# A change to a kernel

A Trainium2 kernel in raw Bass. Each change is traced through the code before it is run; then its result is given, and at the end why.

## The inputs

From the reference program:

~~~python
kernel_name = 'mk_seq_postln_d2_jaxref_r8_2af678'
~~~

The reference program's inputs, by name, type and shape:

~~~text
L0_attn_u: float32 [8, 256, 256]
L0_attn_Wq: float32 [256, 256]
L0_attn_bq: float32 [256]
L0_attn_Wk: float32 [256, 256]
L0_attn_bk: float32 [256]
L0_attn_Wv: float32 [256, 256]
L0_attn_bv: float32 [256]
L0_attn_convq_w: float32 [256, 1, 3]
L0_attn_convq_b: float32 [256]
L0_attn_convk_w: float32 [256, 1, 3]
L0_attn_convk_b: float32 [256]
L0_attn_ssm_kernel: float32 [256, 256]
L0_attn_D_skip: float32 [256]
L0_attn_Wo: float32 [256, 256]
L0_attn_bo: float32 [256]
L0_ffn_ln1_w: float32 [256]
L0_ffn_ln2_w: float32 [256]
L0_ffn_Wq: float32 [256, 256]
L0_ffn_Wk: float32 [256, 256]
L0_ffn_Wv: float32 [256, 256]
L0_ffn_Wo: float32 [256, 256]
L0_ffn_A: float32 [256, 16]
L0_ffn_B: float32 [16, 1024]
L0_ffn_W_in_base: float32 [1024, 256]
L0_ffn_W_up_base: float32 [1024, 256]
L0_ffn_W_down: float32 [256, 1024]
L1_attn_Wq: float32 [256, 256]
L1_attn_Wk: float32 [256, 256]
L1_attn_Wv: float32 [256, 256]
L1_attn_Wo: float32 [256, 256]
L1_ffn_gate_w: float32 [64, 256]
L1_ffn_experts_w1: float32 [64, 176, 256]
L1_ffn_experts_w2: float32 [64, 256, 176]
L1_ffn_shared_gate_up: float32 [704, 256]
L1_ffn_shared_down: float32 [256, 352]
~~~

## The kernel

This version passes the check below. Parts that the changes do not touch are left out, as marked.

~~~python
from contextlib import ExitStack
import numpy as np
import concourse.bass as bass
from concourse import mybir
P = 128
NB, L, D = 8, 256, 256
KT = D // P
TT = L // P
NT = NB * TT
HEADS, HD = 16, 16
PAIR = 2 * HD
GROUPS = P // PAIR
F_MLP = 1024
FT = F_MLP // P
R_MOD = 16
MOD_SCALE = 0.1
E_N, I_N, TOPK = 64, 176, 6
IH = I_N // 2
SH_I = 2 * I_N
SH_TILES = [(0, 128), (128, 128), (256, SH_I - 256)]
PAIRS = NB * L * TOPK
CHUNKS = E_N + (PAIRS - E_N) // P + 1
STREAMS = 16
STREAM = CHUNKS // STREAMS
QUADS = CHUNKS // 4
# ... lines 26 to 35 stand in the diff
YG = 4
HEAD = 2 * RING
LN_EPS, RMS_EPS = 1e-5, 1e-6
NEG = -1e38
ROUND = 8388608.0
F32, BF16 = mybir.dt.float32, mybir.dt.bfloat16
I32, U32 = mybir.dt.int32, mybir.dt.uint32
ALU = mybir.AluOpType
ACT = mybir.ActivationFunctionType
AX = mybir.AxisListType.X
# ... lines 46 to 52 left out
def constants():
    p = np.arange(P)
    c = np.zeros((P, CST_N), np.float32)
    c[:, 0:128] = np.eye(P)
    c[:, 128:192] = np.arange(E_N)
    c[:, 192:256] = np.arange(E_N) * CAP + P
    for n, groups in enumerate(((0, 4, 6), (1, 5, 7), (2,))):
        c[:, 256 + n] = np.isin(p // R_MOD, groups)
    for k in range(2):
        at = 2 * p + k
        chunk = np.where(at < CHUNKS, at % STREAMS * STREAM + at // STREAMS, CHUNKS)
        begins = (at < STREAMS) | (at >= CHUNKS)
        c[:, 259 + k] = chunk
        c[:, CST["former"] + k] = chunk - 1
        c[:, CST["former"] + 2 + k] = np.where(begins, 0, E_N)
# ... lines 68 to 75 stand in the diff
    b[:, 256:384] = p[:, None] < p[None, :]
    tri = np.where(p[None, :] <= p[:, None], 0, NEG)
    b[:, 384:512] = tri
    t = np.arange(L)[:, None]
    f = np.arange(L)[None, :]
    w = 2 * np.pi * ((t * f) % NFFT) / NFFT
    re, im = np.cos(w), -np.sin(w)
    sign = 1.0 - 2.0 * (np.arange(L) % 2)
# ... lines 84 to 87 left out
    fwd = np.concatenate([re, im_packed, im[:, :P], re_nyq], 1)
    fwd = fwd.reshape(KT, P, 6 * P).transpose(1, 0, 2)
    weight = np.where(np.arange(L) == 0, 1.0, 2.0)[:, None] / NFFT
# ... lines 91 to 93 left out
    inv = np.concatenate([ire, iim], 0).reshape(2 * FREQ_TILES, P, L).transpose(1, 0, 2)
    return {
        "blank": blank, "cst": c, "csb": b.astype(mybir.dt.np(BF16)),
        "fwd": np.ascontiguousarray(fwd, np.float32), "inv": np.ascontiguousarray(inv, np.float32),
    }
def build(nc, d):
    x_rows = nc.dram_tensor("x_rows", (X_ROWS, XW), F32, kind="Internal").ap()
    q_parts = nc.dram_tensor("q_parts", (3, P, KT * L), BF16, kind="Internal").ap()
    k_parts = nc.dram_tensor("k_parts", (5, P, KT * L), BF16, kind="Internal").ap()
    y_rows = nc.dram_tensor("y_rows", (Y_ROWS, D), F32, kind="Internal").ap()
    with ExitStack() as ctx:
# ... lines 105 to 111 left out
        part_of, chunk_no, token_row = cst[:, 256:259], cst[:, 259:261], cst[:, 261:261 + TT]
# ... lines 113 to 115 left out
        masks = [csb[:, 384:512].rearrange("p (o k) -> p o k", o=1).broadcast_to([P, n, P]) for n in (4, 2)]
# ... lines 117 to 120 left out
        bo = sb("bo", [P, D])
# ... lines 122 to 127 left out
        gate_w = sb("gate_w", [P, KT, E_N])
        sh_gu = sb("sh_gu", [P, KT, 2 * SH_I])
        sh_dn = sb("sh_dn", [P, len(SH_TILES), D])
        X = sb("X", [P, NT, D])
        TOPW = sb("TOPW", [P, NT, TOPK])
# ... lines 133 to 153 left out
        part = {n: products[:, 2 * i:2 * i + 2].rearrange("p n f d -> p (n f d)").bitcast(BF16)[:, 0:3 * KT * L]
                .rearrange("p (n k l) -> p n k l", n=3, k=KT) for i, n in enumerate("qk")}
        rest = {"q": z, "k": kvT}
        stack = {n: sb(f"stack_{n}", [P, HEADS // KT, KT, L], BF16) for n in "qk"}
# ... lines 158 to 164 left out
        th, mh = sb("th", [P, L]), mixed
        b_stack, m_stack = sb("b_stack", [P, F_MLP], BF16), sb("m_stack", [P, L], BF16)
        gt, gs = sb("gt", [P, 2, L]), sb("gs", [P, 2, L])
        actT = sb("actT", [P, FT, L])
        b_b, b_rest = (actT[:, n * FT // 2:(n + 1) * FT // 2, :].rearrange("p a b -> p (a b)") for n in range(2))
        b_part = [t[:].rearrange("p a b -> p (a b)").bitcast(BF16)[:, 0:F_MLP] for t in (gt, gs, prob)]
# ... lines 171 to 173 left out
        ones_row = sb("ones_row", [P, L])
        x3_row, x3T = sb("x3_row", [P, TT, XW]), sb("x3T", [P, KT, L])
        x3_copy = sb("x3_copy", [P, TT, XW])
        x3, x3_meta = x3_row[:, :, 0:D], x3_row[:, :, D:XW]
        lg8, nlg = sb("lg8", [P, TT, 8]), sb("nlg", [P, TT])
        ex, top8, top8i = sb("ex", [P, TT, E_N]), sb("top8", [P, TT, 8]), sb("top8i", [P, TT, 8], U32)
        idxf, wsum, wrec = sb("idxf", [P, TT, 8]), sb("wsum", [P, TT]), sb("wrec", [P, TT])
        mk, mkb = sb("mk", [P, TT, E_N]), sb("mkb", [P, TT, E_N], BF16)
        seen = sb("seen", [P, E_N], BF16)
# ... lines 183 to 188 left out
        ce, cb, co, crow = (sb(n, [P, 2]) for n in ("ce", "cb", "co", "crow"))
        ef, ctab, table = sb("ef", [P, 2]), sb("ctab", [P, 6]), gs[0:1].rearrange("p a b -> p (a b)").bitcast(I32)
        scr = h1T[:].rearrange("p a b -> p (a b)")[:, 0:6 * E_N].rearrange("p (n e) -> p n e", n=6)
# ... lines 192 to 206 left out
        xc_row = [t[:, 0, :] for t in ring(STREAMS, P, 1, XW)]
# ... lines 208 to 212 left out
        diag = [stack[n][:].rearrange("p h k l -> p (h k l)").bitcast(F32)[:, t * ON_PE * P:(t + 1) * ON_PE * P]
                .rearrange("p (k c) -> p k c", k=ON_PE) for n in "qk" for t in range(2)]
# ... lines 215 to 217 left out
        S = {n: sem(n) for n in (
            "ld_vec ld_mlp p_spare n_varA n_varB n_varD n_varR n_invA n_invB n_invD n_invR ld_u ld_uT ld_cst ld_a ld_ssm ld_b ld_d set_pool set_dve set_pe set_fold ub "
            "a_q a_k a_v a_q_out a_k_out a_v_out a_qc a_kc a_kv a_kvT a_kvT_out a_X a_pr a_Y a_y a_z a_zq a_o a_r a_x1 "
            "b_xn b_hT b_h1 b_h2 b_xT b_q b_k b_v b_first b_rest b_second b_third st_qw st_kw st_q st_k b_v_out b_s b_max b_exp b_rec b_scaled b_pT b_pT_out b_pv b_mixed "
# ... lines 222 to 224 left out
            "ch_a ch_b ch_d ch_r ch_f r_tot r_tab r_row r_table r_fill "
            "m_w0 m_x0 m_w1 m_x1 m_w2 m_x2 m_w3 m_x3 m_ids ch_m r_spot r_all m_xT m_xT_out m_h m_hs m_y m_y_out m_st0 m_st1 m_st2 m_st3 "
            "f_ld0 f_ld1 f_ld2 f_ld3 f_st0 f_st1   f_diag f_sum f_r f_out n_varF n_invF").split()}
        def need(eng, name, value):
            if isinstance(value, int) and value <= 0:
                return
            eng.wait_ge(S[name], value)
        def first(b):
            return isinstance(b, int) and b == 0
        def alone(eng):
            if eng.engine == nc.vector.engine:
                eng.memset(spare[:, 0:1], 0.0)
            else:
                eng.tensor_tensor(spare[:, 1:2], ones_row[:, 0:1], ones_row[:, 1:2], ALU.mult).then_inc(S["p_spare"], 1)
        class Chain:
            def __init__(self, eng, name, per):
                self.eng, self.name, self.per, self.k, self.b = eng, name, per, 0, 0
            def start(self, b, k=0):
                self.b, self.k = b, k
            def step(self, ins):
                self.k += 1
                ins.then_inc(S[self.name], 1)
            def wait(self):
                self.eng.wait_ge(S[self.name], self.b * self.per + self.k)
            def link(self, ins):
                self.step(ins)
                self.wait()
# ... lines 252 to 262 left out
        def turns(eng, parts):
            def turn(it, order=TURN):
                for name in order:
                    b = it - LAG[STAGE.get(name[0], name[0])]
                    if isinstance(b, int) and not 0 <= b < NB:
# ... lines 268 to 274 left out
            with eng.Fori(3, NB - 1) as it:
                turn(it)
            turn(NB - 1)
            turn(NB, LAST_BUT_ONE)
            turn(NB + 1, LAST)
# ... lines 280 to 289 left out
        def quad_values(eng, c, k, most):
            at = slice(4 * c.no + 2 * P * k, 4 * c.no + 2 * P * k + 4) if isinstance(c.no, int) else bass.ds(c.no * 4 + 2 * P * k, 4)
            return nc.values_load_multi_w_load_instructions(table[0:1, at], engines=(eng.engine,), min_val=0, max_val=most,
                                                            skip_runtime_bounds_check_because="the table was clamped where it was worked out")[1]
        def quad_loop(eng, skewed, begin=0):
            def step(i, off):
                for lag, work in enumerate(skewed):
                    c = Quad(i, off - lag)
                    if work and (not isinstance(c.no, int) or begin <= c.no < QUADS):
                        work(c)
            def body(i):
                for off in range(HEAD, HEAD + RING):
                    step(i, off)
            turns_in_all = (QUADS - HEAD) // RING
            assert HEAD + turns_in_all * RING == QUADS and STREAMS * STREAM == CHUNKS
            for off in range(HEAD):
                step(0, off)
            with eng.Fori(0, turns_in_all) as i:
                body(i)
            for off in range(QUADS, QUADS + len(skewed) - 1):
                step(0, off)
        def tile_loop(eng, skewed):
            def step(i, off):
                for lag, work in enumerate(skewed):
                    c = Tile(i, off - lag)
                    if work and (not isinstance(c.no, int) or 0 <= c.no < NT):
                        work(c)
            for off in range(YG):
                step(0, off)
            with eng.Fori(0, NT // YG - 1) as i:
                for off in range(YG, 2 * YG):
                    step(i, off)
            for off in range(NT, NT + len(skewed) - 1):
                step(0, off)
        def tile_of(t, n):
            return t[:, n, :] if isinstance(n, int) else t[:, bass.ds(n, 1), :].rearrange("p o d -> p (o d)")
# ... lines 326 to 333 left out
            return bank[:, n, :].rearrange("p (a b) -> p a b", a=2)
        @block.sync
        def _(sp):
            sp.dma_start(uT[:], d["uT"][0]).then_inc(S["ld_uT"], 16)
            for n in "qkv":
                sp.dma_start(a_w[n][:], d[f"a_w{n}"]).then_inc(S["ld_a"], 16)
            sp.dma_start(fwd[:], d["fwd"]).then_inc(S["ld_ssm"], 16)
# ... lines 341 to 352 stand in the diff
            sp.dma_start(sh_dn[0:SH_I - 256, 2, :], d["sh_dn"][256:SH_I]).then_inc(S["ld_d"], 16)
            def next_uT(b):
                sp.wait_ge(S["a_v"], b)
                n = slice(b, b + 1) if isinstance(b, int) else bass.ds(b, 1)
                sp.dma_start(uT[:], d["uT"][n].rearrange("o p k l -> p (o k) l")).then_inc(S["ld_uT"], 16)
            def stack_up(b):
                def rows(t, a, z):
                    return t[a:z].rearrange("n (e h) c -> (n e) (h c)", e=HD)
                def value(v):
                    return v if isinstance(v, int) else sp.snap(v)
                last = isinstance(b, int) and b == NB - 1
                following = None if last else value(b + 1)
                queries, keys = value(b * 2 + 1), value(b * 2 + 2)
                left = {"q": value(b * 16 + 16), "k": value(b * 32 + 32)}
                if not last:
                    next_uT(following)
                need(sp, "b_third", queries)
                sp.dma_start(q_parts.rearrange("n p c -> p n c"), part["q"].rearrange("p n k l -> p n (k l)")).then_inc(S["st_qw"], 16)
                need(sp, "b_third", keys)
                for a, n in ((0, 3), (3, 2)):
                    sp.dma_start(k_parts[a:a + n].rearrange("n p c -> p n c"), part["k"][:, 0:n].rearrange("p n k l -> p n (k l)")
                                 ).then_inc(S["st_kw"], 16)
                for n, t, first_parts in (("q", q_parts, (0, 0, 0)), ("k", k_parts, (1, 2, 0))):
                    need(sp, f"st_{n}w", left[n])
                    for j, a in enumerate(first_parts):
                        parts = 3 if j < 2 else 2
                        sp.dma_start(stack[n][j * 3 * HD:(j * 3 + parts) * HD].rearrange("p h k l -> p (h k l)"),
# ... lines 380 to 391 stand in the diff
            sp.wait_ge(S["r_table"], 1)
            def load_rows(c):
                s = c.slot(RING)
                rows = quad_values(sp, c, 1, X_ROWS - P)
                need(sp, "m_xT", 2 * (c.no - (RING - 1)))
                need(sp, "m_ids", c.no - (RING - 1))
                for n, row in enumerate(rows):
                    sp.dma_start(xc_row[4 * s + n], x_rows[bass.ds(row, P), :]).then_inc(S[f"m_x{s}"], 16)
            def load_weights(c):
                s = c.slot(RING)
                experts = quad_values(sp, c, 0, E_N)
                need(sp, "m_y", 2 * (c.no - (RING - 1)))
                for n, e in enumerate(experts):
                    sp.dma_start(w_all[4 * s + n], d["e_w"][bass.ds(e, 1)].rearrange("o p c -> p (o c)"), cond=e < E_N
# ... lines 406 to 411 left out
            sp.wait_ge(S["d_scat"], 16 * TT * TOPK * NB)
            for n in range(2):
                load_rows(Quad(0, n))
            quad_loop(sp, [load], begin=2)
        @block.gpsimd
        def _(pool):
            for t in (q_sb, k_sb):
                pool.memset(t[:, :, 0:2], 0.0)
            pool.memset(v1[:, :, :, HD:PAIR], 0.0)
            pool.memset(ones_row[:], 1.0)
            pool.memset(minus_half[:], -0.5)
# ... lines 423 to 436 stand in the diff
                def part(b):
                    pool.wait_ge(S["b_rec"], b * UNITS + u + 1)
                    p = prob[:, u % PROBS, :].rearrange("p (h k) -> p h k", k=w)
                    r = rec[:, u, 0:n].rearrange("p (h o) -> p h o", o=1).broadcast_to([P, n, w])
                    pool.tensor_tensor(p, p, r, ALU.mult).then_inc(S["b_scaled"], 1)
                return part
            def inverse_root(which):
# ... lines 444 to 448 left out
            def C2v(b):
                for i, n in enumerate("qk"):
                    pool.wait_ge(S["b_second"], b * 2 + i + 1)
                    pool.tensor_tensor(part[n][:, 2], rest[n][:], part[n][:, 1], ALU.subtract).then_inc(S["b_third"], 1)
            def C2h(b):
                pool.wait_ge(S["b_xT"], b + 1)
                need(pool, "b_gu", b * FT)
# ... lines 456 to 461 stand in the diff
            def D6(b):
                if first(b):
                    pool.wait_ge(S["r_fill"], 64)
                    alone(pool)
                pool.wait_ge(S["d_dest"], b + 1)
                need(pool, "d_scat", b * 16 * TT * TOPK)
                if isinstance(b, int) and b == NB - 1:
                    pool.wait_ge(S["p_spare"], NB)
                    alone(pool)
                    for n in range(TT * TOPK):
                        place(x3_row, n)
                else:
                    ones = ones_row[:, 0:1].rearrange("p (t o) -> p t o", o=1).broadcast_to([P, TT, XW])
# ... lines 475 to 485 left out
            def spread(c):
                need(pool, "p_spare", c.no + NB + 1)
# ... lines 488 to 502 left out
        def _(pe):
# ... lines 504 to 522 left out
            def A1(b):
                pe.wait_ge(S["ld_uT"], b * 16 + 16)
                if first(b):
                    pe.wait_ge(S["ld_a"], 48)
                need(pe, "b_v_out", b)
                project(psum(4), a_w["q"], uT).then_inc(S["a_q"], 1)
            def A1b(b):
                need(pe, "b_rest", b * 2)
# ... lines 531 to 533 left out
            def A2(b):
                if first(b):
# ... lines 536 to 557 left out
            def inverse(dh):
                def A4(b):
# ... lines 560 to 566 left out
                    if dh == 1 and first(b):
                        pe.wait_ge(S["ld_b"], 96)
# ... lines 569 to 574 left out
            def A5(b):
                pe.wait_ge(S["a_zq"], b + 1)
                by_token(psum(5), z, a_w["o"]).then_inc(S["a_o"], 1)
                if first(b):
                    pe.wait_ge(S["set_fold"], 2)
                    for dh in range(KT):
                        for et in range(KT):
                            mm = pe.matmul(psum(1, dh * D + et * P, dh * D + (et + 1) * P), b_w["v"][:, et, dh * P:(dh + 1) * P],
# ... lines 583 to 590 stand in the diff
            def C2(b):
                pe.wait_ge(S["b_h1"], b + 1)
                pe.wait_ge(S["a_z"], b + 1)
                project(psum(4), b_w["q"], h1T).then_inc(S["b_q"], 1)
                pe.wait_ge(S["b_xT"], b + 1)
                project(psum(5), b_w["k"], h1T).then_inc(S["b_k"], 1)
            def C2v(b):
                pe.wait_ge(S["b_rest"], b * 2 + 1)
                if first(b):
# ... lines 600 to 653 left out
                pe.wait_ge(S["b_h2"], b + 1)
                for kt in range(KT):
                    pe.matmul(psum(1, L, 2 * L), b_a[:, kt, :], h2T[:, kt, :], start=(kt == 0), stop=(kt == KT - 1))
            def B6b(b):
                pe.wait_ge(S["b_mixed"], b + 1)
                pe.matmul(psum(1, 0, L), gather, mixed[:], start=True, stop=True).then_inc(S["b_mod"], 1)
            def mlp(f):
# ... lines 661 to 666 stand in the diff
                        need(pe, "b_act", b * FT + f - 2)
                    for kt in range(KT):
                        pe.matmul(psum(n, L, 2 * L), w_up[:, kt, cols], h2T[:, kt, :], start=(kt == 0), stop=(kt == KT - 1))
                    for kt in range(KT):
                        pe.matmul(psum(n, 0, L), w_in[:, kt, cols], h2T[:, kt, :], start=(kt == 0), stop=False)
                    if f == 0:
                        pe.wait_ge(S["b_mh"], b + 1)
                    pe.matmul(psum(n, 0, L), b_stack[:, cols], m_stack[:], start=False, stop=True).then_inc(S["b_gu"], 1)
# ... lines 675 to 679 left out
                            pe.wait_ge(S["b_act"], b * FT + f + 1)
                        mm = pe.matmul(psum(1, tt * D, (tt + 1) * D), actT[:, f, tt * P:(tt + 1) * P], w_down[:, f, :],
                                       start=(f == 0), stop=(f == FT - 1))
                mm.then_inc(S["b_dn"], 1)
            def D1(b):
                pe.wait_ge(S["b_x2"], b + 1)
                need(pe, "d_pos", b)
# ... lines 687 to 693 stand in the diff
            def D2x(b):
                project(psum(6), d_w["v"], x2T).then_inc(S["d_v"], 1)
            def D2q(b):
                pe.wait_ge(S["d_k_out"], b + 1)
                project(psum(7), d_w["q"], x2T).then_inc(S["d_q"], 1)
            def D3(b):
                pe.wait_ge(S["d_vh"], b + 1)
# ... lines 701 to 704 left out
            def D4l(b):
                pe.wait_ge(S["d_x3T_out"], b + 1)
                pe.wait_ge(S["d_r"], b + 1)
                for tt in range(TT):
                    for kt in range(KT):
                        mm = pe.matmul(psum(6, tt * E_N, (tt + 1) * E_N), x3T[:, kt, tt * P:(tt + 1) * P], gate_w[:, kt, :],
# ... lines 711 to 742 left out
            def DTa(b):
                pe.wait_ge(S["d_pos"], b + 1)
                pe.wait_ge(S["d_dest"], b + 1)
                pe.matmul(psum(6, 0, E_N), onesb, seen[:], start=True, stop=True).then_inc(S["r_tot"], 1)
            def DTb(b):
                pe.wait_ge(S["r_tab"], 1)
                for j in range(4):
                    mm = pe.matmul(bank[0:1, 0, :].rearrange("o (k c j) -> o k c j", k=2, j=2)[:, j % 2, :, j // 2], ctab[:, j:j + 1], ident,
# ... lines 751 to 806 left out
                need(pe, "f_r", c.no - (YG - 1))
                for k in range(ON_PE):
                    mm = pe.matmul(psum(s, 0, D), diag[s][:, k, :], yg[s][:, k, :], start=(k == 0), stop=(k == ON_PE - 1))
                mm.then_inc(S["f_sum"], 1)
            tile_loop(pe, [add_up])
        @block.scalar
        def _(act):
# ... lines 814 to 826 stand in the diff
                        act.wait_ge(S[f"a_{n}"], b + 1)
                        need(act, used, b)
                        for eh in range(KT):
                            i = act.activation(dst[:, eh, at:at + L], psum(bk, eh * L, (eh + 1) * L), ACT.Identity,
                                               bias=column("b" + n, eh))
                        i.then_inc(S[f"a_{n}_out"], 1)
                return part
# ... lines 834 to 838 left out
            def C1(b):
                act.wait_ge(S["b_hT"], b + 1)
                need(act, "b_v", b)
                for kt in range(KT):
                    i = act.activation(h1T[:, kt, :], psum(5, kt * L, (kt + 1) * L), ACT.Identity, scale=column("ln1", kt))
# ... lines 844 to 846 left out
            def C2(b):
                for n, bk, scale, left in (("q", 4, HD ** -0.5, 16), ("k", 5, 1.0, 32)):
                    act.wait_ge(S[f"b_{n}"], b + 1)
                    need(act, f"st_{n}w", b * left)
                    act.activation(part[n][:, 0], psum3(bk), ACT.Copy, scale=scale).then_inc(S["b_first"], 1)
            def C2v(b):
                for i, n in enumerate("qk"):
                    act.wait_ge(S["b_rest"], b * 2 + i + 1)
# ... lines 855 to 882 left out
            def B6b(b):
                act.wait_ge(S["b_mod"], b + 1)
                need(act, "b_mh", b)
                act.activation(th[:], psum(1, 0, L), ACT.Tanh).then_inc(S["b_tanh"], 1)
# ... lines 887 to 896 left out
            def D2(b):
                act.wait_ge(S["d_k_ps"], b + 1)
                need(act, "d_kv", b)
                act.activation(d_k[:], psum3(7), ACT.Copy, scale=float(D) ** 0.5 / L).then_inc(S["d_k_out"], 1)
# ... lines 901 to 904 left out
            def D4m(b):
                act.wait_ge(S["d_max"], b + 1)
                for tt in range(TT):
                    i = act.activation(ex[:, tt, :], psum(6, tt * E_N, (tt + 1) * E_N), ACT.Exp, bias=nlg[:, tt:tt + 1])
                i.then_inc(S["d_ex"], 1)
            def shared(n):
                w = SH_TILES[n][1]
                def part(b):
                    act.wait_ge(S["d_sg"], b * 3 + n + 1)
                    if n == 0 and first(b):
                        act.wait_ge(S["r_fill"], 64)
# ... lines 916 to 918 left out
            turns(act, {"Z1": biased(("q", q_sb, 2, 4, "a_qc")), "Z1b": biased(("k", k_sb, 2, 5, "a_kc"), ("v", v_sb, 0, 4, "a_kv")),
# ... lines 920 to 929 left out
            def collect(c):
                s = c.slot(YG)
                if first(c.no):
                    act.wait_ge(S["m_y"], 2 * QUADS)
                need(act, "f_r", c.no - (YG - 1))
                rows = (slice(c.no * P * TOPK, (c.no + 1) * P * TOPK) if isinstance(c.no, int)
                        else bass.ds(c.no * P * TOPK, P * TOPK))
                act.dma_start(yg[s], y_rows[rows, :].rearrange("(p k) d -> p k d", k=TOPK)).then_inc(S[f"f_ld{s}"], 16)
                if not isinstance(c.no, int):
                    weigh(c)
            def weigh(c):
                w = tile_of(TOPW, c.no)
                for k in range(ON_PE):
                    i = act.activation(diag[c.slot(YG)][:, k, :], ident, ACT.Identity, scale=w[:, k:k + 1])
                i.then_inc(S["f_diag"], 1)
            out = d["out"].rearrange("b (t p) d -> (b t) p d", p=P)
            def put(c):
                h = c.slot(2)
                act.wait_ge(S["f_out"], c.no + 1)
                n = slice(c.no, c.no + 1) if isinstance(c.no, int) else bass.ds(c.no, 1)
                act.dma_start(out[n].rearrange("o p d -> p (o d)"), outb[h]).then_inc(S[f"f_st{h}"], 16)
            act.wait_ge(S["d_dest"], NB)
# ... lines 952 to 956 left out
            for h in range(2):
                act.wait_ge(S[f"f_st{h}"], 16 * (NT // 2))
        @block.vector
        def _(dve):
            ca, cbn, cd = Chain(dve, "ch_a", 7), Chain(dve, "ch_b", 14), Chain(dve, "ch_d", 25)
# ... lines 962 to 964 left out
            def moments(ch, m, tiles=range(TT)):
# ... lines 966 to 973 left out
                return dve.tensor_scalar(m["v"][:, a:z], m["mv"][:, a:z, 1], LN_EPS, None, ALU.add)
            def scaled(m, outs):
                for t, out in outs.items():
                    i = dve.tensor_scalar(out, m["r"][:, t, :], m["mv"][:, t, 0:1], m["y"][:, t:t + 1], ALU.subtract, ALU.mult)
                return i
            def slot(b, tt):
                n = b * TT + tt
                return X[:, n, :] if isinstance(n, int) else X[:, bass.ds(n, 1), :].rearrange("p o d -> p (o d)")
            def slots(t, b):
                return t[:, b * TT:(b + 1) * TT] if isinstance(b, int) else t[:, bass.ds(b * TT, TT)]
# ... lines 984 to 987 left out
            def conv(n, src, dst):
                def part(b):
# ... lines 990 to 995 left out
                    for eh in range(KT):
                        i = dve.tensor_scalar(dst[:, eh, :], src[:, eh, 2:2 + L], col(f"c{n}w", eh, 3, 2), col(f"c{n}b", eh),
                                              ALU.mult, ALU.add)
                    ca.link(i)
                    for j in (1, 0):
                        for eh in range(KT):
                            i = dve.scalar_tensor_tensor(dst[:, eh, :], src[:, eh, j:j + L], col(f"c{n}w", eh, 3, j),
                                                         dst[:, eh, :], ALU.mult, ALU.add)
# ... lines 1004 to 1012 left out
            def A3(b):
                if first(b):
                    dve.wait_ge(S["set_pe"], 3)
                    for n, t in enumerate((tabA, tabB, tabD)):
                        i = dve.tensor_copy(t[:], psum3(n))
                    i.then_inc(S["set_dve"], 1)
                    dve.wait_ge(S["set_dve"], 1)
                dve.wait_ge(S["a_X"], b * 2 + 2)
                for n, left in (("q", 16), ("k", 32)):
                    need(dve, f"st_{n}w", b * left)
                need(dve, "a_y", b * 2)
# ... lines 1024 to 1040 stand in the diff
                for eh in range(KT):
                    i = dve.scalar_tensor_tensor(kv[:, eh, :], kv[:, eh, :], col("skip", eh), psum(4, eh * L, (eh + 1) * L),
                                                 ALU.mult, ALU.add)
                i.then_inc(S["a_z"], 1)
                dve.wait_ge(S["a_z"], b + 1)
                dve.wait_ge(S["a_qc"], b + 1)
                need(dve, "b_third", b * 2 - 1)
                need(dve, "a_o", b)
                dve.tensor_tensor(z[:], kv[:], qc[:], ALU.mult).then_inc(S["a_zq"], 1)
                if first(b):
                    dve.wait_ge(S["set_fold"], 1)
                    dve.tensor_tensor(woa, psum(1, 0, KT * P).rearrange("p (k r) -> p k r", k=KT),
                                      same_head.rearrange("p (o r) -> p o r", o=1).broadcast_to([P, KT, P]), ALU.mult
# ... lines 1054 to 1061 stand in the diff
                dve.wait_ge(S["a_r"], b + 1)
                moments(ca, m).then_inc(S["n_varA"], 1)
            def A5o(b):
                dve.wait_ge(S["n_invA"], b + 1)
                scaled(nrm["A"], {tt: slot(b, tt) for tt in range(TT)}).then_inc(S["a_x1"], 1)
            def A6(b):
                dve.wait_ge(S["a_x1"], b + 1)
# ... lines 1069 to 1074 left out
                dve.tensor_scalar(nrm["R"]["v"][:], ms[:], RMS_EPS, None, ALU.add).then_inc(S["n_varR"], 1)
            def A6o(b):
                dve.wait_ge(S["n_invR"], b + 1)
                for tt in range(TT):
                    i = dve.tensor_scalar(xn[:, tt, :], slot(b, tt), nrm["R"]["y"][:, tt:tt + 1], None, ALU.mult)
                i.then_inc(S["b_xn"], 1)
            def C1(b):
# ... lines 1082 to 1093 stand in the diff
                    if u == 0:
                        cbn.start(b)
                    if u < UNITS:
                        dve.wait_ge(S["b_s"], b * UNITS + u + 1)
                        need(dve, "b_exp", (b - 1) * UNITS + u + 1)
                        dve.tensor_reduce(nmx[:, u, 0:512 // w], bank[:, u % 2, :].rearrange("p (h k) -> p h k", k=w), AX, ALU.max,
                                          negate=True).then_inc(S["b_max"], 1)
# ... lines 1101 to 1106 left out
            def B6(b):
# ... lines 1108 to 1110 left out
                cbn.step(dve.scalar_tensor_tensor(m_stack[:], th[:], MOD_SCALE, psum(1, L, 2 * L), ALU.mult, ALU.mult))
                cbn.link(dve.scalar_tensor_tensor(mh[lower], th[lower], MOD_SCALE, bank[lower, 1, L:2 * L], ALU.mult, ALU.mult))
                cbn.link(dve.tensor_tensor(mh[lower], mh[lower], m_stack[lower], ALU.subtract))
                cbn.link(dve.tensor_copy(m_stack[lower], mh[lower]))
                dve.tensor_tensor(m_stack[last], mh[last], m_stack[last], ALU.subtract).then_inc(S["b_mh"], 1)
            def mlp(f):
                def part(b):
# ... lines 1118 to 1121 left out
                    cbn.link(dve.scalar_tensor_tensor(gs[:, f % 2, :], gt[:, f % 2, :], 1.0, psum(n, 0, L), ALU.add, ALU.mult))
# ... lines 1123 to 1125 left out
            def B8(b):
                dve.wait_ge(S["b_dn"], b + 1)
                m = nrm["B"]
                for tt in range(TT):
                    i = dve.scalar_tensor_tensor(m["r"][:, tt, :], slot(b, tt), 2.0, psum(1, tt * D, (tt + 1) * D), ALU.mult, ALU.add)
# ... lines 1131 to 1137 left out
            def D2(b):
# ... lines 1139 to 1144 left out
                for eh in range(KT):
                    i = dve.tensor_tensor_scan(d_cs[:, eh, :], ones_row[:], d_kv[:, eh, :], 0.0, ALU.mult, ALU.add)
# ... lines 1147 to 1151 left out
            def D3(b):
# ... lines 1153 to 1155 left out
                dve.tensor_tensor(m["r"][:], psum3(6), x2[:], ALU.add).then_inc(S["d_r"], 1)
# ... lines 1157 to 1163 left out
            def D4m(b):
                dve.wait_ge(S["d_lg"], b + 1)
                alone(dve)
                for tt in range(TT):
                    i = dve.max(lg8[:, tt, :], psum(6, tt * E_N, (tt + 1) * E_N))
# ... lines 1169 to 1181 left out
            def D4k(b):
                for k in range(TOPK):
                    for tt in range(TT):
                        if k == 0:
                            i = dve.tensor_scalar(mk[:, tt, :], iota, idxf[:, tt, 0:1], None, ALU.is_equal)
                        else:
                            dst = mkb if k == TOPK - 1 else mk
                            i = dve.scalar_tensor_tensor(dst[:, tt, :], iota, idxf[:, tt, k:k + 1], mk[:, tt, :], ALU.is_equal, ALU.add)
# ... lines 1190 to 1192 left out
            def D4w(b):
                cd.link(dve.tensor_reduce(wsum[:], top8[:, :, 0:TOPK], AX, ALU.add))
                cd.link(dve.reciprocal(wrec[:], wsum[:]))
                cd.step(dve.tensor_tensor(slots(TOPW, b), top8[:, :, 0:TOPK],
                                          wrec[:].rearrange("p (t o) -> p t o", o=1).broadcast_to([P, TT, TOPK]), ALU.mult))
            def shared(n):
                w = SH_TILES[n][1]
                def part(b):
                    dve.wait_ge(S["d_sgt"], b * 3 + n + 1)
                    cd.link(dve.scalar_tensor_tensor(sgs[0:w, :], sgt[0:w, :], 1.0, bank[0:w, 7, 0:L], ALU.add, ALU.mult))
# ... lines 1203 to 1207 left out
            def D5p(b):
                dve.wait_ge(S["d_rank"], b + 1)
                for tt in range(TT):
                    i = dve.tensor_tensor(pos[:, tt, :], psum(6, 128 + tt * E_N, 192 + tt * E_N), region, ALU.add)
                i.then_inc(S["d_pos"], 1)
                for tt in range(TT):
                    cd.link(dve.tensor_tensor(seen[:], seen[:], mkb[:, tt, :], ALU.add))
            def D5h(b):
# ... lines 1216 to 1220 left out
                cd.link(dve.tensor_reduce(destf[:], hit[:], AX, ALU.add))
                need(dve, "d_copied", b)
                need(dve, "d_scat", b * 16 * TT * TOPK)
                cd.step(dve.tensor_copy(x3_meta[:, :, 1:1 + TOPK], idxf[:, :, 0:TOPK]))
                cd.link(dve.tensor_copy(x3_meta[:, :, 0], token_row))
                cd.step(dve.tensor_scalar(token_row, token_row, float(L * TOPK), None, ALU.add))
                dve.tensor_copy(desti[:].rearrange("p (t k) -> p t k", t=TT), destf[:]).then_inc(S["d_dest"], 1)
            def SD(b):
                dve.wait_ge(S["d_sd"], b + 1)
                for tt in range(TT):
                    i = dve.tensor_tensor(slot(b, tt), psum(7, tt * D, (tt + 1) * D), x3[:, tt, :], ALU.add)
                i.then_inc(S["d_base"], 1)
            cr = Chain(dve, "ch_r", 0)
            def DTa(b):
                dve.wait_ge(S["r_tot"], 1)
                tot = psum(6, 0, E_N)
                cr.link(dve.tensor_scalar(cn, tot, 1.0 / P, (P - 1.0) / P - 0.5 + 0.5 / P / 2, ALU.mult, ALU.add))
                cr.link(dve.tensor_scalar(cn, cn, ROUND, None, ALU.add))
                cr.link(dve.tensor_scalar(cn, cn, -ROUND, None, ALU.add))
                cr.step(dve.scalar_tensor_tensor(pad_e, cn, -float(P), tot, ALU.mult, ALU.add))
                cr.link(dve.tensor_tensor_scan(cum, ones_row[:, 0:E_N], cn, 0.0, ALU.mult, ALU.add))
                for k in range(2):
                    cr.step(dve.scalar_tensor_tensor(scr[:, 0, :], cum, chunk_no[:, k:k + 1], ones_row[:, 0:E_N], ALU.is_le, ALU.mult,
                                                     accum_out=ce[:, k:k + 1]))
                    cr.step(dve.scalar_tensor_tensor(scr[:, 1, :], cum, chunk_no[:, k:k + 1], cn, ALU.is_le, ALU.mult,
                                                     accum_out=cb[:, k:k + 1]))
                    cr.link(dve.scalar_tensor_tensor(scr[:, 2, :], cum, former_no[:, k:k + 1], ones_row[:, 0:E_N], ALU.is_le, ALU.mult,
                                                     accum_out=ef[:, k:k + 1]))
                    cr.link(dve.scalar_tensor_tensor(scr[:, 2, :], iota, ce[:, k:k + 1], pad_e, ALU.is_equal, ALU.mult,
                                                     accum_out=co[:, k:k + 1]))
# ... lines 1251 to 1257 stand in the diff
                cr.link(dve.tensor_tensor(ef[:], ef[:], kept, ALU.mult))
                dve.tensor_tensor(ctab[:, 0:4:2], ef[:], ctab[:, 4:6], ALU.max).then_inc(S["r_tab"], 1)
                for k in range(2):
                    i = dve.tensor_scalar(spot[:, k, :], ident, ctab[:, 4 + k:5 + k], None, ALU.mult)
                i.then_inc(S["r_spot"], 1)
            def DTb(b):
                dve.wait_ge(S["r_row"], 1)
                dve.tensor_copy(table, bank[0:1, 0, :]).then_inc(S["r_table"], 1)
                dve.wait_ge(S["r_all"], 1)
                cr.link(dve.tensor_copy(expert_of.rearrange("p (c k) -> p k c", k=2), psum3(6)[:, :, 0:P]))
# ... lines 1268 to 1274 left out
            cm = Chain(dve, "ch_m", 1)
# ... lines 1276 to 1280 left out
            def places(c):
# ... lines 1282 to 1285 left out
                for n in range(4):
                    at, s = 4 * c.no + n, 4 * c.slot(RING) + n
                    meta = xc_row[s][:, D:XW]
                    e = expert_of[:, at:at + 1] if isinstance(c.no, int) else expert_of[:, bass.ds(at, 1)]
# ... lines 1290 to 1292 left out
                for n in range(4):
                    s = 4 * c.slot(RING) + n
                    i = dve.tensor_tensor(ids[:, s:s + 1], xc_row[s][:, D:D + 1], choice[:, s:s + 1], ALU.add)
# ... lines 1296 to 1303 left out
            cf = Chain(dve, "ch_f", 3)
            m = nrm["F"]
            def add_last(c):
# ... lines 1307 to 1310 left out
                cf.link(dve.scalar_tensor_tensor(m["r"][:, h, :], yg[s][:, ON_PE, :], tile_of(TOPW, c.no)[:, ON_PE:TOPK],
                                                 tile_of(X, c.no), ALU.mult, ALU.add))
                dve.wait_ge(S["f_sum"], c.no + 1)
                dve.tensor_tensor(m["r"][:, h, :], m["r"][:, h, :], psum(s, 0, D), ALU.add).then_inc(S["f_r"], 1)
# ... lines 1315 to 1322 left out
def layouts(x):
    def tiles(a, p=P):
        return np.ascontiguousarray(a.reshape(-1, p, a.shape[-1]).swapaxes(0, 1))
    def transposed(name):
        return tiles(x[name].T)
    def channel(name):
        return x[name].reshape(KT, P, -1).swapaxes(0, 1).reshape(P, -1)
    u = x["L0_attn_u"]
    a = {"u": u, "uT": np.ascontiguousarray(u.swapaxes(1, 2).reshape(NB, KT, P, L).swapaxes(1, 2))}
    a["vec"] = np.concatenate([channel(n) for n in (
        "L0_attn_bq", "L0_attn_bk", "L0_attn_bv", "L0_attn_convq_b", "L0_attn_convk_b", "L0_attn_D_skip", "L0_ffn_ln1_w",
        "L0_ffn_ln2_w", "L0_attn_convq_w", "L0_attn_convk_w")], 1)
    a["bo"] = np.ascontiguousarray(np.broadcast_to(x["L0_attn_bo"], (P, D)))
# ... lines 1336 to 1340 left out
    for n in "qk":
        a[f"b_w{n}"] = transposed(f"L0_ffn_W{n}")
        a[f"b_w{n}"] = np.ascontiguousarray(a[f"b_w{n}"].reshape(P, KT, KT, HEADS // KT, HD).swapaxes(3, 4).reshape(P, KT, D))
    a["b_wo"], a["b_a"], a["b_b"] = tiles(x["L0_ffn_Wo"]), tiles(np.tile(x["L0_ffn_A"], (1, P // R_MOD))), np.tile(x["L0_ffn_B"], (P // R_MOD, 1))
# ... lines 1345 to 1347 left out
    a["sh_dn"] = np.ascontiguousarray(x["L1_ffn_shared_down"].T)
    w1, w2 = x["L1_ffn_experts_w1"].swapaxes(1, 2), x["L1_ffn_experts_w2"].swapaxes(1, 2)
    w = np.zeros((E_N + 1, P, WW), np.float32)
    for k in range(KT):
        w[:E_N, :, k * (IA + 64):k * (IA + 64) + I_N] = w1[:, k * P:(k + 1) * P]
    w[:E_N, :, WW - 2 * D:WW - D] = w2[:, 0:IA]
    for rows in (0, 64):
        w[:E_N, rows:rows + IB, WW - D:] = w2[:, IA:]
    a["e_w"] = w
    return a
def kernel(**inputs):
    import concourse.bacc as bacc
    from concourse.bass_utils import run_bass_kernel_spmd
    arrays = {n: np.ascontiguousarray(a) for n, a in layouts({n: np.asarray(v) for n, v in inputs.items()}).items()}
# ... lines 1362 to 1364 left out
    d["out"] = nc.dram_tensor("out", (NB, L, D), F32, kind="ExternalOutput").ap()
# ... lines 1366 to 1368 left out
~~~

## The check

Each version is built for the chip and then run in the instruction-level simulator with its race detector on. The run must end, and the outputs must be finite and agree with the reference within bounds. A version can fail by a data race, a semaphore race, a deadlock, NaN or inf, wrong values, a read of memory that it has not written, or a refusal by the build. The simulator fills memory that was never written with NaN and refuses most reads of bytes that still belong to an earlier tile.

## Change 1, to the kernel above

~~~diff
--- before.py
+++ after.py
@@ -26,10 +26,9 @@
 IA, IB = 128, I_N - 128
 WW = KT * (IA + 64) + 2 * D
 CAP = P + NB * L
-SPARE = CHUNKS - PAIRS // P
-X_ROWS = E_N * CAP + (SPARE + 1) * P
+X_ROWS = E_N * CAP + P
 XW = D + 8
-Y_ROWS = PAIRS + (E_N + SPARE + 1) * P
+Y_ROWS = PAIRS + (E_N + 1) * P
 NFFT = 2 * L
 FREQ_TILES = L // P
 RING = STREAMS // 4
@@ -68,8 +67,8 @@
     c[:, 261:261 + TT] = (np.arange(TT) * P + p[:, None]) * TOPK
     c[:, CST["heads"]:CST["heads"] + P] = p[:, None] // HD == p[None, :] // HD
     c[:, CST["gather"]:CST["gather"] + P] = (p[:, None] % PAIR < HD) & (p[:, None] % HD == p[None, :] % R_MOD)
-    blank = np.full((E_N + SPARE + 1, P, XW - D), -1, np.float32)
-    blank[:, :, 0] = PAIRS + np.arange((E_N + SPARE + 1) * P).reshape(-1, P)
+    blank = np.full((E_N + 1, P, XW - D), -1, np.float32)
+    blank[:, :, 0] = PAIRS + np.arange((E_N + 1) * P).reshape(-1, P)
     b = np.zeros((P, CSB_N), np.float32)
     b[:, 0:128] = np.eye(P)
     b[:, 128:256] = 1
@@ -341,12 +340,16 @@
             sp.dma_start(ssm[:], d["ssm"]).then_inc(S["ld_ssm"], 16)
             sp.dma_start(inv[:], d["inv"]).then_inc(S["ld_ssm"], 16)
             sp.dma_start(a_w["o"][:], d["a_wo"]).then_inc(S["ld_ssm"], 16)
+            u = d["u"].rearrange("b (t p) d -> p (b t) d", p=P)
+            sp.dma_start(X[:, 0:TT, :], u[:, 0:TT, :]).then_inc(S["ld_u"], 16)
+            sp.dma_start(bo[:], d["bo"]).then_inc(S["ld_u"], 16)
             for t, n in ((b_wo, "b_wo"), (b_a, "b_a"), (b_b, "b_b"), *((b_w[n], f"b_w{n}") for n in "qkv")):
                 sp.dma_start(t if n == "b_b" else t[:], d[n]).then_inc(S["ld_b"], 16)
             for t, n in ((w_in, "w_in"), (w_up, "w_up"), (w_down, "w_down")):
                 sp.dma_start(t[:], d[n]).then_inc(S["ld_mlp"], 16)
             for n in "qkvo":
                 sp.dma_start(d_w[n][:], d[f"d_w{n}"]).then_inc(S["ld_d"], 16)
+            sp.dma_start(X[:, TT:, :], u[:, TT:, :]).then_inc(S["ld_d"], 16)
             sp.dma_start(gate_w[:], d["gate_w"]).then_inc(S["ld_d"], 16)
             sp.dma_start(sh_gu[:], d["sh_gu"]).then_inc(S["ld_d"], 16)
             sp.dma_start(sh_dn[:, 0:2, :], d["sh_dn"][0:256].rearrange("(k p) n -> p k n", p=P)).then_inc(S["ld_d"], 16)
@@ -380,12 +383,14 @@
                                      rows(t, a, a + parts)).then_inc(S[f"st_{n}"], 16)
             stack_up(0)
             sp.wait_ge(S["set_pool"], 1)
+            for n in "qk":
+                sp.wait_ge(S[f"st_{n}"], 48)
             def blank(rows, at, n):
                 sp.dma_start(rows[:, :, 0:D], zeros[:].rearrange("p (o d) -> p o d", o=1).broadcast_to([P, n, D])
                              ).then_inc(S["r_fill"], 16)
                 sp.dma_start(rows[:, :, D:XW], d["blank"][at:at + n].rearrange("n p w -> p n w")).then_inc(S["r_fill"], 16)
             blank(x_rows[0:E_N * CAP].rearrange("(e c) d -> c e d", c=CAP)[0:P], 0, E_N)
-            blank(x_rows[E_N * CAP:].rearrange("(n p) d -> p n d", p=P), E_N, SPARE + 1)
+            blank(x_rows[E_N * CAP:].rearrange("(n p) d -> p n d", p=P), E_N, 1)
             with sp.Fori(1, NB - 1) as b:
                 stack_up(b)
             stack_up(NB - 1)
@@ -423,14 +428,16 @@
             pool.memset(seen[:], 0.0)
             pool.memset(zeros[:], 0.0).then_inc(S["set_pool"], 1)
             pool.wait_ge(S["ld_vec"], 16)
+            def biased(a, z):
+                pool.tensor_tensor(X[:, a:z, :], X[:, a:z, :], bo[:].rearrange("p (o n) -> p o n", o=1).broadcast_to([P, z - a, D]),
+                                   ALU.add).then_inc(S["ub"], 1)
             def A3(b):
                 pool.wait_ge(S["a_pr"], b + 1)
                 pool.tensor_tensor(Yre, pr[0], pr[1], ALU.subtract)
                 pool.tensor_tensor(Yim, pr[2], pr[3], ALU.add).then_inc(S["a_Y"], 1)
                 if first(b):
                     pool.wait_ge(S["ld_u"], 32)
-                    pool.tensor_tensor(X[:], X[:], bo[:].rearrange("p (o n) -> p o n", o=1).broadcast_to([P, NT, D]),
-                                       ALU.add).then_inc(S["ub"], 1)
+                    biased(0, TT)
             def unit(u):
                 w = P if u < GROUPS else L
                 n = 512 // w
@@ -456,6 +463,9 @@
                 at = VEC["ln2"]
                 pool.tensor_tensor(h2T[:], xnT[:], vec[:, at:at + KT].rearrange("p (k o) -> p k o", o=1).broadcast_to([P, KT, L]),
                                    ALU.mult).then_inc(S["b_h2"], 1)
+                if first(b):
+                    pool.wait_ge(S["ld_d"], 144)
+                    biased(TT, NT)
             def place(rows, n):
                 pool.indirect_dma_start(x_rows, bass.IndirectOffsetOnAxis(ap=desti[:, n:n + 1].bitcast(U32), axis=0),
                                         rows[:, n // TOPK, :], None).then_inc(S["d_scat"], 16)
@@ -583,8 +593,6 @@
                                            woa[:, et, :], start=True, stop=True)
                     mm.then_inc(S["set_fold"], 1)
             def C1(b):
-                if first(b):
-                    pe.wait_ge(S["set_dve"], 8)
                 pe.wait_ge(S["b_xn"], b + 1)
                 pe.wait_ge(S["a_r"], b + 1)
                 turn_tiles(psum(5), xn).then_inc(S["b_hT"], 1)
@@ -661,6 +669,7 @@
                 def part(b):
                     if f == 0 and first(b):
                         pe.wait_ge(S["ld_mlp"], 48)
+                        pe.wait_ge(S["set_dve"], 8)
                     n = (0, 2, 3)[f % 3]
                     cols = slice(f * P, (f + 1) * P)
                     if f >= 3:
@@ -687,7 +696,7 @@
                 turn_tiles(psum(6), x2).then_inc(S["d_xT"], 1)
             def D2(b):
                 if first(b):
-                    pe.wait_ge(S["ld_d"], 128)
+                    pe.wait_ge(S["ld_d"], 144)
                 pe.wait_ge(S["d_xT_out"], b + 1)
                 need(pe, "d_base", b)
                 project(psum(7), d_w["k"], x2T).then_inc(S["d_k_ps"], 1)
@@ -814,13 +823,11 @@
             act.dma_start(vec[:], d["vec"]).then_inc(S["ld_vec"], 16)
             act.dma_start(cst[:], d["cst"]).then_inc(S["ld_cst"], 16)
             act.dma_start(csb[:], d["csb"]).then_inc(S["ld_cst"], 16)
-            act.wait_ge(S["ld_a"], 48)
-            act.dma_start(X[:], d["u"].rearrange("b (t p) d -> p (b t) d", p=P)).then_inc(S["ld_u"], 16)
-            act.dma_start(bo[:], d["bo"]).then_inc(S["ld_u"], 16)
             def column(name, kt):
                 return vec[:, VEC[name] + kt:VEC[name] + kt + 1]
             act.wait_ge(S["ld_vec"], 16)
             act.wait_ge(S["set_pool"], 1)
+            act.activation(th[:, 0:1], ones_row[:, 0:1], ACT.Identity)
             def biased(*names):
                 def part(b):
                     for n, dst, at, bk, used in names:
@@ -1024,17 +1031,6 @@
                 for n, (bk, tab) in enumerate(((4, tabA), (5, tabB), (4, tabB), (5, tabD))):
                     i = dve.tensor_tensor(pr[n], psum3(bk), tab[:], ALU.mult)
                 i.then_inc(S["a_pr"], 1)
-                if first(b):
-                    dve.wait_ge(S["ld_b"], 96)
-                    cs = Chain(dve, "set_dve", 0)
-                    cs.k = 1
-                    cs.link(dve.tensor_copy(b_part[0], b_b))
-                    cs.link(dve.tensor_tensor(b_rest, b_b, b_part[0], ALU.subtract))
-                    cs.link(dve.tensor_copy(b_part[1], b_rest))
-                    cs.link(dve.tensor_tensor(b_part[2], b_rest, b_part[1], ALU.subtract))
-                    cs.link(dve.tensor_scalar(b_stack[:], b_part[0], part_of[:, 0:1], None, ALU.mult))
-                    for n in (1, 2):
-                        cs.link(dve.scalar_tensor_tensor(b_stack[:], b_part[n], part_of[:, n:n + 1], b_stack[:], ALU.mult, ALU.add))
             def A4(b):
                 dve.wait_ge(S["a_y"], b * 2 + 2)
                 dve.wait_ge(S["a_kv"], b + 1)
@@ -1054,8 +1050,8 @@
                                       ).then_inc(S["set_fold"], 1)
             def A5(b):
                 dve.wait_ge(S["a_o"], b + 1)
-                if first(b):
-                    dve.wait_ge(S["ub"], 1)
+                if isinstance(b, int) and b < 2:
+                    dve.wait_ge(S["ub"], b + 1)
                 m = nrm["A"]
                 ca.start(b, 4)
                 dve.tensor_tensor(m["r"][:], psum3(5), slots(X, b), ALU.add).then_inc(S["a_r"], 1)
@@ -1082,12 +1078,24 @@
                 if first(b):
                     dve.wait_ge(S["set_fold"], 3)
                     dve.tensor_copy(b_wvo[:], psum3(1)).then_inc(S["set_fold"], 1)
+                    cs.k = 1
+                    cs.link(dve.tensor_copy(b_part[0], b_b))
+                    cs.link(dve.tensor_tensor(b_rest, b_b, b_part[0], ALU.subtract))
+                    cs.link(dve.tensor_copy(b_part[1], b_rest))
+                    cs.link(dve.tensor_tensor(b_part[2], b_rest, b_part[1], ALU.subtract))
+            cs = Chain(dve, "set_dve", 0)
+            def stacked(b):
+                cs.link(dve.tensor_scalar(b_stack[:], b_part[0], part_of[:, 0:1], None, ALU.mult))
+                for n in (1, 2):
+                    cs.link(dve.scalar_tensor_tensor(b_stack[:], b_part[n], part_of[:, n:n + 1], b_stack[:], ALU.mult, ALU.add))
             def C2(b):
                 for i, (n, bk, scale) in enumerate((("q", 4, HD ** -0.5), ("k", 5, 1.0))):
                     dve.wait_ge(S["b_first"], b * 2 + i + 1)
                     need(dve, "b_third", b * 2 + i - 1)
                     dve.scalar_tensor_tensor(rest[n][:], psum3(bk), scale, part[n][:, 0], ALU.mult, ALU.subtract
                                              ).then_inc(S["b_rest"], 1)
+                if first(b):
+                    stacked(b)
             def unit(u):
                 w = P if u < GROUPS else L
                 def part(b):
@@ -1251,7 +1259,7 @@
                 cr.link(dve.tensor_tensor(cb[:], chunk_no, cb[:], ALU.subtract))
                 cr.link(dve.scalar_tensor_tensor(co[:], cb[:], float(P), co[:], ALU.mult, ALU.add))
                 cr.link(dve.scalar_tensor_tensor(crow[:], ce[:], float(CAP), co[:], ALU.mult, ALU.add))
-                cr.step(dve.tensor_scalar(ctab[:, 1:4:2], crow[:], float(P), None, ALU.add))
+                cr.step(dve.tensor_scalar(ctab[:, 1:4:2], crow[:], float(P), float(E_N * CAP), ALU.add, ALU.min))
                 cr.step(dve.tensor_scalar(ef[:], ef[:], float(E_N - 1), None, ALU.min))
                 cr.link(dve.tensor_scalar(ctab[:, 4:6], ce[:], float(E_N - 1), None, ALU.min))
                 cr.link(dve.tensor_tensor(ef[:], ef[:], ctab[:, 4:6], ALU.is_equal))
~~~

### Trace

1. Hunks in order.
- Constants: `X_ROWS` and `Y_ROWS` lose `SPARE` blocks, and `blank` shrinks to `E_N + 1` blocks.
- SP loads: X is split, with tiles 0..1 and `bo` on `ld_u` and the rest on `ld_d`.
- SP `stack_up`: waits on `st_q`/`st_k` 48, and the second `blank` covers one block.
- Pool: bias in two parts on `ub`, the second in `C2h`.
- PE: the `set_dve` 8 wait moves from `C1` to `mlp(0)`, and D2 waits for `ld_d` 144.
- ACT: X and `bo` loads and a wait on `ld_a` removed, and an Identity into `th[:, 0:1]` added.
- DVE: the `b_stack` build moves from A3 to C1 and C2, and `ub` is waited for at b = 0 and 1.
- DVE `DTa`: row table clamped to `E_N * CAP`.

2. Counts. `ld_u`: two DMAs, 32, and Pool waits for 32. `ld_d`: four `d_w`, X, `gate_w`, `sh_gu`, two `sh_dn`, which is 9 × 16 = 144. PE D2 and Pool both wait for 144, the full sum, so no partial count can satisfy either. `r_fill`: two `blank` calls of two DMAs, 64, matching `pool.wait_ge(S["r_fill"], 64)`. `st_q` and `st_k`: three stack loads each for b = 0, 48 each, and no later one is issued before the wait.

3. X. Does DVE read a slot before its bias? At b=0 it waits for `ub` 1, from `biased(0, TT)` after `ld_u` 32. At b=1 it waits for `ub` 2, from `biased(TT, NT)` after `ld_d` 144. The dynamic loop starts at turn 3, so b=1 in A5 is a Python integer if A has lag 0, 1 or 2 (1, 2 or 3 would be needed to spoil it, and turns end at NB+1). Later b follow on the same queue. DVE's `A5o(0)` writes slots 0 and 1, and the second bias touches 2 to 15: disjoint.

4. Can `ub` 2 deadlock? Pool `C2h(0)` needs `b_xT` 1. PE `A1(1)` has `need(pe, "b_v_out", b)`, so the v projection of item 0 precedes item 1's A stage, and PE's `C2(0)` waits for `b_xT` before that. Pool would have to place A(1)'s inverse root before `C2h(0)` to make a cycle. TURN and LAG are left out, but the printed dependencies put C(0) before A(1). No cycle is visible.

5. `b_stack` build. A3's `dve.wait_ge(S["ld_b"], 96)` is gone; who orders the read of `b_b`? DVE C1 waits for `set_fold` 3. The third increment is PE's in A5, after PE's `if dh == 1 and first(b): pe.wait_ge(S["ld_b"], 96)` in A4. The chain reaches DVE through PE. `cs` is assigned after the C1 definition but before any call, so the closure finds it.

6. Chain values. `set_dve` is 1 after the table copies; `cs.k = 1`, four links give 5, three in `stacked` give 8. PE waits for 8 before `mlp(0)`, the first printed reader of `b_stack`. Every step waits for its predecessor, as the Trainium skill's VectorE page demands for a same-engine read after write.

7. Lifetime of the scratch. `b_part` lies in gt, gs and prob. ACT's exponentials into prob follow `b_max`, issued by DVE after C2(0). The gate tanh follows `b_gu`, which follows PE's wait for 8. `b_b` and `b_rest` in actT are finished in C1(0), and actT is next rewritten by the MLP. The declarations at 158 to 164 are left out, so other aliases cannot be checked.

8. PE C1 without the `set_dve` wait: does a write of banks 0 to 2 pass the table copies? `b_xn` comes from DVE after its own wait for `set_dve` 1, so the copies are done. This closes.

9. ACT Identity: `ones_row` is set by Pool before the `zeros` memset that increments `set_pool`, and each Q7 core works in order, so completion of the later memset on all cores covers it. `th` is next written by Tanh and read by DVE after `b_tanh`. No bias operand is needed, as in `weigh`.

10. Row table. PAIRS = 12288, CHUNKS = 64 + 95 + 1 = 160, old SPARE = 64. A used chunk has row at most (e+1)·CAP − P, below `E_N * CAP`, so the clamp leaves it alone. A spare chunk has ce = 64 and co = j·128, formerly row E_N·CAP + (j+1)·128; now every one becomes E_N·CAP exactly. The read ends at E_N·CAP + 128 = X_ROWS: in bounds, and filled by the second `blank`. The immediates are legal for a two-op `tensor_scalar`.

11. Where do spare outputs go? `ids` is `xc_row[s][:, D:D + 1]` plus a choice. The blank block's column 0 holds PAIRS + 64·128 + p, and its other metadata is −1, so no expert matches. All spare chunks therefore scatter to the same 128 rows of `y_rows`, 20480 to 20607, the last of Y_ROWS = 20608. Formerly block E_N + 1 + j gave each spare chunk its own rows.

12. Are those scatters ordered? Used chunks number at most 159.5 rounded, and for ordinary routing about 96 + 32 = 128, leaving about 32 spare. With chunk = at % 16 · 10 + at // 16, chunks 130 to 159 sit at at % 16 = 13, 14, 15. Quad 3 holds at 12 to 15: chunks 120, 130, 140, 150. Three of its four scatters name rows 20480 to 20607, and the next such is quad 7. Completion semaphores are `m_st0` to `m_st3`, and nothing printed waits between the four scatters of one quad. The Trainium skill's DMA page says DMAs through the same engine are not ordered. Lines 488 to 502 of `spread` are left out, so a wait per scatter or a filter is not excluded.

13. Values. `collect` reads only rows below PAIRS, so the junk rows never reach the output; both writers store results of zero rows. Wrong values cannot follow; only the race detector can object, if it tracks the rows that an indirect DMA really names.

14. Weighing. Counts, bias split and moved build all close. What stands out is the overlap of spare chunks in `y_rows`: unordered writes to equal rows, where the passing kernel gave every spare chunk its own. The forecast is a data race there, with real doubt because `spread` is unseen.

Verdict before the run: it fails with a data race (chance of passing: 48 in 100).

### Result

The version failed with a data race.

~~~text
RaceCondition: Single-core race (core 0)
WRITE(y_rows) without proper synchronization with prior op WRITE(y_rows) that updates m_st3 to 48, but this WRITE only waited on m_st3 >= 32. Both are SDMA packets (numbered per (queue, engine) ring, over the whole run, in the order their producers registered them): prior is packet #110 on SWDGE queue 0 (qPoolDynamic) engine 0; current is packet #111 on SWDGE queue 0 (qPoolDynamic) engine 0: same ring (engine 0), but no packet from #110 up to (not including) #111 carries DMB or WB, and a bit on the later packet itself orders nothing before it. Remedy: DMB or WB on the earlier packet (or one be [cut]
Prior Instruction I-1887 :  PL DMACopy out=[dt.float32@y_rows_set:[[256, 20608], [1, 256]]] in=[dt.float32@d_wk_set:[[512, 128], [1, 256]], dt.uint32@ids_set+14:[[16, 128], [1, 1]], R[Pool_last_index_1885]] queue=qPoolDynamic mode=Copy oob_is_err=True cce_op=AluOpType.bypass single_packet=False ant_dge_precooked=False  update:S[m_st3]+=16
Current Instruction I-1890 :  PL DMACopy out=[dt.float32@y_rows_set:[[256, 20608], [1, 256]]] in=[dt.float32@d_wk_set+256:[[512, 128], [1, 256]], dt.uint32@ids_set+15:[[16, 128], [1, 1]], R[Pool_last_index_1888]] queue=qPoolDynamic mode=Copy oob_is_err=True cce_op=AluOpType.bypass single_packet=False ant_dge_precooked=False  update:S[m_st3]+=16
~~~

## Trying a fix

Step 12 found it. I-1887 and I-1890 scatter through `ids_set+14` and `+15`: n = 2, 3 of slot 3. Count 48 fits quad 3, chunks 140 and 150, both spare. The clamp gave them one id block; distinct ids need separate source blocks, so rows, `blank` and clamp return together.

~~~diff
--- before.py
+++ after.py
@@ -27,7 +27,8 @@
 WW = KT * (IA + 64) + 2 * D
 CAP = P + NB * L
-X_ROWS = E_N * CAP + P
+SPARE = CHUNKS - PAIRS // P
+X_ROWS = E_N * CAP + (SPARE + 1) * P
 XW = D + 8
-Y_ROWS = PAIRS + (E_N + 1) * P
+Y_ROWS = PAIRS + (E_N + SPARE + 1) * P
 NFFT = 2 * L
 FREQ_TILES = L // P
@@ -68,6 +69,6 @@
     c[:, CST["heads"]:CST["heads"] + P] = p[:, None] // HD == p[None, :] // HD
     c[:, CST["gather"]:CST["gather"] + P] = (p[:, None] % PAIR < HD) & (p[:, None] % HD == p[None, :] % R_MOD)
-    blank = np.full((E_N + 1, P, XW - D), -1, np.float32)
-    blank[:, :, 0] = PAIRS + np.arange((E_N + 1) * P).reshape(-1, P)
+    blank = np.full((E_N + SPARE + 1, P, XW - D), -1, np.float32)
+    blank[:, :, 0] = PAIRS + np.arange((E_N + SPARE + 1) * P).reshape(-1, P)
     b = np.zeros((P, CSB_N), np.float32)
     b[:, 0:128] = np.eye(P)
@@ -391,5 +392,5 @@
                 sp.dma_start(rows[:, :, D:XW], d["blank"][at:at + n].rearrange("n p w -> p n w")).then_inc(S["r_fill"], 16)
             blank(x_rows[0:E_N * CAP].rearrange("(e c) d -> c e d", c=CAP)[0:P], 0, E_N)
-            blank(x_rows[E_N * CAP:].rearrange("(n p) d -> p n d", p=P), E_N, 1)
+            blank(x_rows[E_N * CAP:].rearrange("(n p) d -> p n d", p=P), E_N, SPARE + 1)
             with sp.Fori(1, NB - 1) as b:
                 stack_up(b)
@@ -1260,5 +1261,5 @@
                 cr.link(dve.scalar_tensor_tensor(co[:], cb[:], float(P), co[:], ALU.mult, ALU.add))
                 cr.link(dve.scalar_tensor_tensor(crow[:], ce[:], float(CAP), co[:], ALU.mult, ALU.add))
-                cr.step(dve.tensor_scalar(ctab[:, 1:4:2], crow[:], float(P), float(E_N * CAP), ALU.add, ALU.min))
+                cr.step(dve.tensor_scalar(ctab[:, 1:4:2], crow[:], float(P), None, ALU.add))
                 cr.step(dve.tensor_scalar(ef[:], ef[:], float(E_N - 1), None, ALU.min))
                 cr.link(dve.tensor_scalar(ctab[:, 4:6], ce[:], float(E_N - 1), None, ALU.min))
~~~

Each spare chunk again reads its own block, whose column 0 names 128 rows of `y_rows` of its own, so the scatters of one quad no longer meet. At most 64 spares end at `X_ROWS` exactly, and `r_fill` still totals 64. The X split, moved `b_stack` build and waits stay. The race arose after all turns, so no race or deadlock was reported in them; the remaining risk is wrong values, since the outputs were not yet compared, or a fault in the later quads or the final tile loop, whose printed code the change leaves alone. Chance of passing: 91 in 100.

The patched version passed the check.

The check passed, so the run confirms that separate blocks end the race; the patched version was not run on a chip. It cures the overlap and adds no wait. It gives up the smaller `x_rows`, `y_rows` and `blank`, and the clamp. "distinct ids need separate source blocks" is too strong: the printed `ids` addition could also offset them. No run tested the split bias or moved build alone.

## Why change 1 failed

The rule that decides the case is the message's and the Trainium skill's DMA page's: two DMAs on one queue are not ordered in their writes by the queue alone. A wait for the earlier one's full semaphore count before the later one is issued orders them; the message also names a DMB or WB bit on the earlier packet.

Before the change, a row and an id block for each spare chunk kept the destinations disjoint, so no order was needed.

A chip would not be harmed in its output: `collect` reads y rows 0 to 12287 only, and the contested rows are never read.

The trace in hindsight. The forecast was right. Steps 10 to 12 decided it.

Step 3 is false in "b=1 in A5 is a Python integer if A has lag 0, 1 or 2": the loop starts at 3, so lag 2 makes b = 1 a loop value at turn 3; only 0 or 1 serve. Step 12's "at most 159.5 rounded" is to be read as 159: 64 + 12224 // 128.

Its "about 32 spare" is a guess about routing, and so is "Three of its four scatters": chunk 130 is spare only if at most 130 chunks are used. That chunks 140 and 150 are both spare is inferred from the message and the patched run; the ids themselves are not printed. Step 4 rested on the left-out TURN and LAG, step 7 on left-out aliases, step 11 on the left-out choice lines, step 12 on the left-out `spread`. The result settles that no sufficient wait stands between the two scatters it names. The patched version keeps the split bias and moved stack build and passes, so those doubts did not fail the check.

To carry over. When a change makes several padding chunks share one source block, follow the destination ids stored in that block: scatters that were disjoint can then name the same rows, and they then need an order that the queue does not give, such as a wait for the earlier one's full count.
